# A change to a kernel

A Trainium2 kernel in raw Bass. Each change is traced through the code before it is run; then its result is given, and at the end why.

## The inputs

From the reference program:

~~~python
kernel_name = 'mk_decoder_preln_d2_seqx_r8_765c23'
~~~

The reference program's inputs, by name, type and shape:

~~~text
x: float32 [16, 64, 128]
ctx_1024: float32 [16, 64, 128]
fside_BxSx4_0: float32 [16, 64, 4]
L0_attn_Wr: float32 [1024, 128]
L0_attn_br: float32 [1024]
L0_attn_Wk: float32 [1024, 128]
L0_attn_bk: float32 [1024]
L0_attn_Wv: float32 [1024, 128]
L0_attn_bv: float32 [1024]
L0_attn_Wo: float32 [128, 1024]
L0_attn_bo: float32 [128]
L0_attn_time_decay: float32 [1024]
L0_attn_U: float32 [1024]
L0_xattn_Wq: float32 [1024, 128]
L0_xattn_bq: float32 [1024]
L0_xattn_Wk: float32 [1024, 128]
L0_xattn_bk: float32 [1024]
L0_xattn_Wv: float32 [1024, 128]
L0_xattn_bv: float32 [1024]
L0_xattn_Wo: float32 [128, 1024]
L0_xattn_bo: float32 [128]
L0_xattn_Wg: float32 [16, 8]
L0_xattn_bg: float32 [16]
L0_ffn_w_gate: float32 [384, 128]
L0_ffn_w_up: float32 [384, 128]
L0_ffn_w_down: float32 [128, 384]
L1_attn_W_qkv: float32 [128, 384]
L1_attn_b_qkv: float32 [384]
L1_xattn_Wq: float32 [128, 16, 8]
L1_xattn_Wk: float32 [128, 16, 8]
L1_xattn_Wv: float32 [128, 16, 8]
L1_xattn_Wo: float32 [16, 8, 128]
L1_ffn_rhs: float32 [128, 128]
~~~

## The kernel

This version passes the check below. Parts that the changes do not touch are left out, as marked.

~~~python
import math
from contextlib import ExitStack
import numpy as np
import concourse.bass as bass
from concourse import mybir
F32 = mybir.dt.float32
BF16 = mybir.dt.bfloat16
ALU = mybir.AluOpType
ACT = mybir.ActivationFunctionType
AX = mybir.AxisListType
P = 128
B, S, D = 16, 64, 128
TOK = B * S
HALF = TOK // 2
TILES = TOK // P
H = 16
NCH = 8
HID = 3
BLK = 32
LN_EPS = 1e-5
MAGIC = 12582912.0
QMAX16 = 32767.0
TWO_PI_HI = 6.28125
TWO_PI_LO = 2.0 * math.pi - 6.28125
PI_IN = 3.141592
CONST_COLS = dict(ident=128, mean=128, t_rem=64, scan_mask=512, head_mask=8, half_mask=2, q_delta=16, pick=135, j_mask=8, phase=1, low=1, high=1,
                  turn=1)
PAR_COLS = dict(br=8, bk=8, bv=8, td=8, u=8, bo=1, xbq=8, xbk=8, xbv=8, xbo=1, bg=2, wg=16, abq=1, abk=1, abv=16,
                box_n=128)
def offsets(cols):
    at, found = 0, {}
    for name, n in cols.items():
        found[name] = (at, at + n)
        at += n
    return found, at
CONST_AT, CONST_N = offsets(CONST_COLS)
PAR_AT, PAR_N = offsets(PAR_COLS)
class Semaphores:
    pass
def build_program(nc, xT, ctxT, boxes, rkvo, par_in, const_in, xw_in, ffn_in, l1_in, out, g_scratch):
    with ExitStack() as ctx:
        def sb(name, shape, dt=F32):
            return ctx.enter_context(nc.sbuf_tensor(name, shape, dt))
        def sem(name):
            return ctx.enter_context(nc.semaphore(name))
        pA, pB, pC, pD = (ctx.enter_context(nc.psum_tensor(n, [P, 1024], F32)) for n in ("pA", "pB", "pC", "pD"))
# ... lines 47 to 49 left out
        xn = sb("xn", [P, TOK])
# ... lines 51 to 59 left out
        der = sb("der", [P, 40])
# ... lines 61 to 64 left out
        def c(name):
            a, b = CONST_AT[name]
            return const[:, a:b]
        def p(name, i=None, n=1):
            a, b = PAR_AT[name]
            return par[:, a:b] if i is None else par[:, bass.ds(a + i, n)]
        ident, mean_w = c("ident"), c("mean")
        def carver(arena):
            at = [0]
            def carve(n):
                at[0] += n
                assert at[0] <= arena.shape[1], at[0]
                return arena[:, at[0] - n:at[0]]
            return carve
# ... lines 79 to 117 left out
        xb1 = [cl(P) for _ in range(2)]
        q1 = [cl(2 * P).rearrange("p (b g n) -> p b g n", b=2, g=2) for _ in range(2)]
        km1 = [cl(8 * P).rearrange("p (h t) -> p h t", h=8) for _ in range(2)]
# ... lines 121 to 141 left out
        s.const_in = sem("const_in")
# ... lines 143 to 150 left out
        s.wo_in1 = sem("wo_in1")
        s.g_out = sem("g_out")
        s.g_in0 = sem("g_in0")
        s.g_in = sem("g_in")
        s.ctx_in0 = sem("ctx_in0")
        s.ctx_in1 = sem("ctx_in1")
        s.out_out = sem("out_out")
        s.consts_set = sem("consts_set")
        s.par_set = sem("par_set")
        s.bd_zero = sem("bd_zero")
        s.dve_step = sem("dve_step")
        s.box_a = sem("box_a")
        s.box_b = sem("box_b")
        s.box_wh_abs = sem("box_wh_abs")
        s.box_wh_ln = sem("box_wh_ln")
        s.box_wh = sem("box_wh")
        s.box_f = sem("box_f")
        s.box_abs = sem("box_abs")
        s.box_ln = sem("box_ln")
# ... lines 170 to 184 left out
        s.ln_done = sem("ln_done")
# ... lines 186 to 247 left out
        s.xb_done = sem("xb_done")
        s.a_qk = sem("a_qk")
        s.a_q = sem("a_q")
        s.a_kd = sem("a_kd")
        s.a_vp = sem("a_vp")
        s.a_v = sem("a_v")
        s.a_s = sem("a_s")
# ... lines 255 to 293 left out
        def var_bank(n, h):
            return half(pC if n == 2 else pB, h)
        def half(t, h):
            return t[:, h * HALF:(h + 1) * HALF]
        def heads(t, n=H):
            return t.rearrange("p (h k) -> p h k", h=n)
        def cols(t, n):
            return t.unsqueeze(2).to_broadcast([t.shape[0], t.shape[1], n])
        def rows(t, n):
            return t.unsqueeze(1).to_broadcast([t.shape[0], n, t.shape[1]])
        def o_place(cc):
            return (pD, 130 * cc) if cc < 3 else (pD, 512 + 130 * (cc - 3)) if cc < 6 else (pB, 512 + 130 * (cc - 6))
        block = ctx.enter_context(nc.Block())
        def run_steps(eng, step):
            step(0, 0, True, True, False, False)
            step(1, 1, True, True, True, False)
            with eng.Fori(2, TILES - 3, 2) as t:
                step(t, 0, True, True, True, True)
                step(t + 1, 1, True, True, True, True)
            step(TILES - 2, 0, True, True, True, True)
            step(TILES - 1, 1, False, True, True, True)
            step(TILES, 0, False, False, True, True)
            step(TILES + 1, 1, False, False, False, True)
        def run_tiles(eng, step):
            step(0, 0, False, True)
            with eng.Fori(1, TILES - 2, 2) as t:
                step(t, 1, True, True)
                step(t + 1, 0, True, True)
            step(TILES - 1, 1, True, False)
        def run_chunks(eng, step):
            for n in range(4):
                step(n, n // 2, n % 2, n // 2 % 2, True, n > 0, n)
            with eng.Fori(2, NCH - 1, 2) as ch:
                for j in range(4):
                    step(2 * ch + j, ch + j // 2, j % 2, j // 2 % 2, True, True, 99)
            step(2 * NCH, NCH, 0, 0, False, True, 99)
        @block.sync
        def _(sp):
            for h in range(2):
                sp.dma_start(half(x, h), half(xT, h)).then_inc(s.x_in[h], 16)
            sp.dma_start(const[:], const_in).then_inc(s.const_in, 16)
            sp.dma_start(par[:], par_in).then_inc(s.par_in, 16)
            for i in range(4):
                sp.dma_start(raw_m[32 * i:32 * i + 32, :], boxes[i % 2].partition_broadcast(32)).then_inc(s.boxes_in, 16)
            for j in range(2):
                sp.dma_start(w_rkv[j], rkvo[j, :, 0:384]).then_inc(w_in[j], 16)
                sp.dma_start(w_o[j], rkvo[j, :, 384:512]).then_inc(wo_in[j], 16)
            sp.dma_start(xw[:], xw_in).then_inc(s.xw_in, 16)
            for j in range(2):
                sp.dma_start(ctx_b[j], ctxT[:, j * P:(j + 1) * P]).then_inc(ctx_in[j], 16)
            sp.dma_start(ffn_w[:], ffn_in).then_inc(s.ffn_in, 16)
            sp.dma_start(l1w[:], l1_in).then_inc(s.l1_in, 16)
            def weights_rkv(ch, j):
                sp.wait_ge(s.r_psum, 2 * (ch + j) - 2)
                sp.dma_start(w_rkv[j], rkvo[bass.ds(ch + j, 1), :, 0:384].rearrange("o p n -> p (o n)")).then_inc(w_in[j], 16)
            def weights_o(ch, j):
                sp.wait_ge(s.o_acc, 2 * (ch + j) - 2)
                sp.dma_start(w_o[j], rkvo[bass.ds(ch + j, 1), :, 384:512].rearrange("o p n -> p (o n)")).then_inc(wo_in[j], 16)
            with sp.Fori(2, NCH - 1, 2) as ch:
                for j in range(2):
                    weights_rkv(ch, j)
                    weights_o(ch, j)
            for hd in range(H):
                if hd % 8 == 0:
                    sp.wait_ge(s.g_log, 5 + hd)
                sp.dma_start(g_scratch.rearrange("(b o q) (h m) -> h q (b o) m", o=4, q=16, m=S)[hd],
                             g_sb[16 * (hd % 8):16 * (hd % 8) + 16, 4096 * (hd // 8):4096 * (hd // 8) + 4096]
                             .rearrange("p (k m) -> p k m", m=S)).then_inc(s.g_out, 16)
            sp.wait_ge(s.g_out, 16 * 16)
            by_tile = g_scratch.rearrange("(t p) k -> p t k", p=P)
            sp.dma_start(logg[:, 0:1], by_tile[:, 0:1]).then_inc(s.g_in0, 16)
            sp.dma_start(logg[:, 1:TILES], by_tile[:, 1:TILES]).then_inc(s.g_in, 16)
            with sp.Fori(2, TILES - 1, 2) as t:
                for j in range(2):
                    sp.wait_ge(s.vx_psum, t + j - 1)
                    sp.dma_start(ctx_b[j], ctxT[:, bass.ds((t + j) * P, P)]).then_inc(ctx_in[j], 16)
            sp.wait_ge(s.a_vp, TILES)
            for j in range(2):
                sp.dma_start(xb1[j], ctxT[:, j * P:(j + 1) * P]).then_inc(ctx1_in[j], 16)
            with sp.Fori(2, TILES - 1, 2) as t:
                for j in range(2):
                    sp.wait_ge(s.a_vp, TILES + t + j - 1)
                    sp.dma_start(xb1[j], ctxT[:, bass.ds((t + j) * P, P)]).then_inc(ctx1_in[j], 16)
            for h in range(2):
                sp.wait_ge(s.t_y, h + 1)
                sp.dma_start(out.rearrange("(t p) d -> p t d", p=P)[:, 4 * h:4 * h + 4, :],
                             half(yo, h).rearrange("p (t d) -> p t d", d=D)).then_inc(s.out_out, 16)
            sp.wait_ge(s.out_out, 32)
        @block.tensor
        def _(pe):
            def mm(o, l, r, start=True, stop=True, **kw):
                return nc.tensor.matmul(o, l, r, start=start, stop=stop, **kw)
            def ln_mean(n, h):
                mm(half(pA, h), mean_w, half(x, h)).then_inc(s.ln_mean, 1)
            def ln_var(n, h):
                pe.wait_ge(s.ln_sq, 2 * n + h + 1)
                mm(var_bank(n, h), mean_w, half(sq, h)).then_inc(s.ln_var, 1)
# ... lines 391 to 402 left out
            def x_q(t):
                for cc in range(NCH):
                    last = mm(pA[:, cc * P:(cc + 1) * P], wq[:, cc * P:(cc + 1) * P], xn[:, bass.ds(t * P, P)])
                last.then_inc(s.q_psum, 1)
            def x_k(t, u):
                pe.wait_ge(ctx_in[u], 8 * t + 16 - 8 * u)
                for cc in range(NCH):
                    last = mm(pC[:, cc * P:(cc + 1) * P], wk[:, cc * P:(cc + 1) * P], ctx_b[u])
                last.then_inc(s.kx_psum, 1)
            def x_v(t, u):
                pe.wait_ge(s.kx_done, 2 * t + 2)
                for sl in range(2):
                    last = mm(half(pC, sl), ctx_b[u], wv[:, 512 * sl:512 * sl + 512])
                last.then_inc(s.vx_psum, 1)
            def box_product(first, end):
                pe.wait_ge(s.gw_set, 1)
                for n in range(first, end):
                    cc, j = n // 8, n % 8
                    if n in (0, 4):
                        pe.wait_ge(s.box_sin, 1 + n // 4)
                    if n >= 2:
                        pe.wait_ge(s.g_relu, n - 1)
                    mm(half(pD, n % 2), turns[:, cc * P:(cc + 1) * P], feat[:, j * HALF:(j + 1) * HALF])\
                        .then_inc(s.g_psum, 1)
# ... lines 427 to 473 left out
            def x_out_transposed(t, u):
                pe.wait_ge(s.on_done, t + 1)
                for cc in range(NCH):
                    last = nc.tensor.transpose(pB[:, cc * P:(cc + 1) * P], on_x[u][:, cc * P:(cc + 1) * P], ident)
                last.then_inc(s.to_psum, 1)
            def x_wo(t, u):
                pe.wait_ge(s.ot_done, t + 1)
                for cc in range(NCH):
                    last = mm(pD[:, 0:P], wo[:, cc * P:(cc + 1) * P], ot_x[u][:, cc, :], start=cc == 0, stop=cc == NCH - 1)
                last.then_inc(s.wo_psum, 1)
# ... lines 484 to 532 left out
            pe.wait_ge(s.ln_xc, 4)
            pe.wait_ge(s.ln_done, 3)
            x_q(0)
            pe.wait_ge(s.ln_done, 4)
            pe.wait_ge(s.ln_ln, 4)
            run_tiles(pe, xattn)
# ... lines 539 to 545 left out
            def spread_max(n):
                pe.wait_ge(s.f_amax, n + 1)
                mm(pD[:, 512:640], mean_w, f_diag).then_inc(s.f_bc, 1)
            spread_max(0)
            pe.wait_ge(s.f_q3, 1)
# ... lines 551 to 569 left out
            def attention(base, cross):
                wq1, wk1, wv1 = ((l1w[:, (3 * cross + i) * P:(3 * cross + i + 1) * P]) for i in range(3))
                def project(t, u, first):
                    n = base + t
                    if cross:
                        pe.wait_ge(ctx1_in[u], 8 * t + 16 - 8 * u)
                    else:
                        pe.wait_ge(s.xb_done, t + 1)
                    if not first:
                        pe.wait_ge(s.a_q, 2 * n)
                        pe.wait_ge(s.a_kd, n)
                        pe.wait_ge(s.a_v, 4 * n)
                    mm(pC[:, 512:640], wq1, xn[:, bass.ds(t * P, P)])
                    mm(pC[:, 640:768], wk1, xb1[u]).then_inc(s.a_qk, 1)
                    mm(pC[:, 0:P], xb1[u], wv1).then_inc(s.a_vp, 1)
                def step(t, u, nxt, now, prev, prev2):
                    v, n = 1 - u, base + t
                    static = isinstance(t, int)
                    if now:
                        pe.wait_ge(s.a_q, 2 * n + 2)
                        pe.wait_ge(s.a_kd, n + 1)
                        for b in range(2):
                            if not static or n >= 1:
                                pe.wait_ge(s.a_sd, 2 * n - 1 + b)
                            mm(half(pA, b), q1[u][:, b, :, :].rearrange("p g n -> p (g n)"),
                               km1[u][:, :, 64 * b:64 * b + 64]).then_inc(s.a_s, 1)
                    if prev2 and cross:
                        pe.wait_ge(s.a_on, n - 1)
                        if not static or t >= 3:
                            pe.wait_ge(s.a_x, n - 2)
                        nc.tensor.transpose(pD[:, 0:P], on1[u], ident).then_inc(s.a_to, 1)
                    if static and t == TILES + 1 and not cross:
                        ln_var(4, 0)
                    if prev:
                        pe.wait_ge(s.a_pt, 2 * n)
                        pe.wait_ge(s.a_v, 4 * n)
                        if not static or n >= 2:
                            pe.wait_ge(s.a_on, n - 1)
                        for b in range(2):
                            for g in range(2):
                                for cc in range(4):
                                    last = mm(pD[64 * b:64 * b + 64, 512 + 72 * g + 18 * cc:512 + 72 * g + 18 * cc + 18],
                                              pt1[v][:, 4 * b + cc, 64 * g:64 * g + 64], v1[v][b][:, 4 * g + cc, :, :])
                        last.then_inc(s.a_o, 1)
                    if static and t == TILES and not cross:
                        pe.wait_ge(s.a_x, 4)
                        ln_mean(4, 0)
                    if nxt:
                        project(t + 1, v, False)
                    if prev2 and cross:
                        pe.wait_ge(s.a_ot, t - 1)
                        mm(pD[:, P:2 * P], l1w[:, 6 * P:7 * P], ot1[u]).then_inc(s.a_wo, 1)
                    if prev2 and not cross:
                        pe.wait_ge(s.a_om, n - 1)
                        if not static or t >= 3:
                            pe.wait_ge(s.a_x, n - 2)
                        for d in range(8):
                            last = mm(pD[:, 0:P], c("pick")[:, 7 - d:7 - d + P],
                                      om1[u][:, d, :, :].rearrange("p j h -> p (j h)"), start=d == 0, stop=d == 7)
                        last.then_inc(s.a_to, 1)
                    if now:
                        for b in range(2):
                            pe.wait_ge(s.a_sd, 2 * n + 1 + b)
                            if not static or n >= 1:
                                pe.wait_ge(s.a_pt, 2 * n - 1 + b)
                            for cc in range(4 * b, 4 * b + 4):
                                last = nc.tensor.transpose(pB[:, cc * P:(cc + 1) * P], s1[u][:, cc * P:(cc + 1) * P],
                                                           ident)
                            last.then_inc(s.a_tp, 1)
                    if static and cross and t < 2:
                        last_weights(t)
                    if static and cross and t == TILES:
                        tokens_first(0)
# ... lines 643 to 647 left out
            for h in range(2):
                ln_var(3, h)
            pe.wait_ge(s.ln_done, 7)
            def tokens_first(h):
                for j in range(4 * h, 4 * h + 4):
                    last = nc.tensor.transpose(pA[:, j * P:(j + 1) * P], x[:, j * P:(j + 1) * P], ident)
                last.then_inc(s.t_x, 1)
            def last_weights(t):
                if t == 0:
                    nc.tensor.transpose(pD[:, 2 * P:3 * P], l1w[:, 7 * P:8 * P], ident).then_inc(s.r_t, 1)
                else:
                    pe.wait_ge(s.r_q, 1)
                    nc.tensor.transpose(pD[:, 3 * P:3 * P + 64].bitcast(BF16), r8T[:], ident16[:]).then_inc(s.r_qs, 1)
                    pe.wait_ge(s.r_dg, 1)
                    mm(pD[:, 2 * P:3 * P], mean_w, r_diag).then_inc(s.r_row_p, 1)
                    pe.wait_ge(s.r_row_s, 1)
            step, project = attention(0, 0)
# ... lines 665 to 692 left out
        def _(act):
            def ln_square(n, h):
                act.wait_ge(s.ln_xc, 2 * n + h + 1)
                nc.scalar.activation(half(sq, h), half(xc, h), ACT.Square).then_inc(s.ln_sq, 1)
            def ln_rstd(n, h):
                act.wait_ge(s.ln_var, 2 * n + h + 1)
                nc.scalar.activation(half(sq, h), var_bank(n, h), ACT.Ln, bias=eps[:]).then_inc(s.ln_ln, 1)
                act.wait_ge(s.ln_ln, 2 * n + h + 1)
                nc.scalar.activation(half(sq, h), half(sq, h), ACT.Exp, scale=-0.5).then_inc(s.ln_rstd, 1)
            def layer_norm(n):
                for h in range(2):
                    ln_square(n, h)
                for h in range(2):
                    ln_rstd(n, h)
            TABLES = "natural_log_exp_and_others"
# ... lines 708 to 716 left out
            def side(t, h):
                return t[:, 2048 * h:2048 * h + 2048]
# ... lines 719 to 742 left out
            def log_g(columns):
                act.wait_ge(s.g_relu, 16)
                nc.scalar.activation(g_sb[:, columns], g_sb[:, columns], ACT.Ln, bias=der[:, 28:29]).then_inc(s.g_log, 1)
            act.wait_ge(s.par_set, 5)
            def rwkv(n, ch, h, u, front, back, n_static):
                if front:
# ... lines 749 to 751 left out
                    if n_static >= 2:
                        act.wait_ge(s.sume_done, n - 1)
                    nc.scalar.activation(e_sh[h][:, 1:HALF + 1], z_sb[h], ACT.Exp, bias=p("bk", ch)).then_inc(s.e_done, 1)
                    act.wait_ge(s.par_set, 5)
                    act.wait_ge(s.k_psum, n1)
# ... lines 757 to 761 left out
                if back:
                    act.wait_ge(s.d_done, n)
                    nc.scalar.activation(er[1 - h], er[1 - h], ACT.Ln).then_inc(s.d_log, 1)
                    act.wait_ge(s.d_log, n)
                    nc.scalar.activation(er[1 - h], er[1 - h], ACT.Exp, scale=-1.0).then_inc(s.d_inv, 1)
                if front:
                    act.wait_ge(s.par_set, 5)
# ... lines 769 to 773 left out
                if n_static < 3:
                    for k in (range(0, 4), range(4, 10), range(10, 16))[n_static]:
                        act.wait_ge(s.g_psum, k + 1)
                        nc.scalar.activation(g_sb[:, k * HALF:(k + 1) * HALF], half(pD, k % 2), ACT.Relu,
                                             bias=der[:, 26 + k // 8:27 + k // 8]).then_inc(s.g_relu, 1)
                if n_static == 3:
                    log_g(slice(0, 2048))
# ... lines 781 to 783 left out
            def x_values(t, u):
                act.wait_ge(s.vx_psum, t + 1)
                for b in range(2):
                    for sl in range(2):
                        nc.scalar.activation(v_bd[u][b][64 * sl:64 * sl + 64, :, sl, 0:64],
                                             pC[64 * b:64 * b + 64, 512 * sl:512 * sl + 512]
                                             .rearrange("p (c d) -> p c d", c=NCH), ACT.Copy).then_inc(s.vx_done, 1)
            def x_out(t, u):
                act.wait_ge(s.to_psum, t + 1)
                nc.scalar.activation(ot_x[u].rearrange("p c t -> p (c t)"), pB[:, :], ACT.Copy).then_inc(s.ot_done, 1)
            def xattn(t, u, prev, nxt):
                if prev:
                    x_out(t - 1, 1 - u)
                act.wait_ge(s.t_psum, t + 1)
                nc.scalar.activation(pt_x[u].rearrange("p c t -> p (c t)"), pB[:, :], ACT.Exp).then_inc(s.pt_done, 1)
                if nxt:
                    if prev:
                        act.wait_ge(s.o_psum, t)
                    x_values(t + 1, 1 - u)
# ... lines 803 to 812 left out
            nc.scalar.activation(ffn_wT[:, 0:1024], pC[:, :], ACT.Copy)
            nc.scalar.activation(ffn_wT[:, 1024:1152], pA[:, 512:640], ACT.Copy).then_inc(s.w_done, 1)
            ln_square(2, 0)
            ln_rstd(2, 0)
# ... lines 817 to 823 left out
                    act.wait_ge(s.h_psum, 2 * HID * k + j + 1)
                    nc.scalar.activation((gate, up)[k][:, j * HALF:(j + 1) * HALF], banks[j], ACT.Copy)\
                        .then_inc(s.h_done, 1)
            act.wait_ge(s.f_q3, 2)
            for i in range(2):
                nc.scalar.activation(sig[:, 1536 * i:1536 * i + 1536], gate[:, 1536 * i:1536 * i + 1536], ACT.Sigmoid,
                                     scale=small[:, 10:11]).then_inc(s.h_sig, 1)
            nc.scalar.preload_act_table_set(TABLES)
            def attention(base, cross):
                def values(t, u, static_n):
                    n = base + t
                    act.wait_ge(s.a_ones, 12)
                    act.wait_ge(s.a_vp, n + 1)
                    if static_n is None or static_n >= 2:
                        act.wait_ge(s.a_o, n - 1)
                    for b in range(2):
                        for sl in range(2):
                            nc.scalar.activation(v1[u][b][64 * sl:64 * sl + 64, :, sl, 0:8],
                                                 pC[64 * b:64 * b + 64, 0:P].rearrange("p (c s d) -> p c s d", c=8, s=2)
                                                 [:, :, sl, :], ACT.Copy).then_inc(s.a_v, 1)
                def step(t, u, nxt, now, prev, prev2):
                    v, n = 1 - u, base + t
                    if prev2 and cross:
                        act.wait_ge(s.a_to, n - 1)
                        nc.scalar.activation(ot1[u], pD[:, 0:P], ACT.Copy).then_inc(s.a_ot, 1)
                    if nxt:
                        values(t + 1, v, base + t + 1 if isinstance(t, int) else None)
                    if isinstance(t, int) and t == TILES and cross:
                        act.wait_ge(s.t_x, 1)
                        nc.scalar.activation(half(xt, 0), half(pA, 0), ACT.Copy).then_inc(s.t_xs, 1)
                        act.wait_ge(s.t_xc, 1)
                        nc.scalar.activation(half(sqt, 0), half(xct, 0), ACT.Square).then_inc(s.t_sq, 1)
                    if isinstance(t, int) and t == TILES + 1 and not cross:
                        ln_square(4, 0)
                        ln_rstd(4, 0)
                    if now:
                        for b in range(2):
                            act.wait_ge(s.a_tp, 2 * n + 1 + b)
                            nc.scalar.activation(pt1[u][:, 4 * b:4 * b + 4, :].rearrange("p c t -> p (c t)"), half(pB, b),
                                                 ACT.Exp).then_inc(s.a_pt, 1)
                return step, values
            layer_norm(3)
            step, values = attention(0, 0)
            values(0, 0, 0)
            run_steps(act, step)
            ln_square(4, 1)
            step, values = attention(TILES, 1)
            values(0, 0, TILES)
            ln_rstd(4, 1)
            run_steps(act, step)
            def rstd_of_tokens(h):
                st = small[:, 128 + 8 * h:132 + 8 * h]
                act.wait_ge(s.t_ss, h + 1)
                nc.scalar.activation(st, st, ACT.Ln, bias=eps[:], scale=1.0 / D).then_inc(s.t_ln, 1)
                act.wait_ge(s.t_ln, h + 1)
                nc.scalar.activation(st, st, ACT.Exp, scale=-0.5).then_inc(s.t_rs, 1)
            rstd_of_tokens(0)
            act.wait_ge(s.t_x, 2)
            nc.scalar.activation(half(xt, 1), half(pA, 1), ACT.Copy).then_inc(s.t_xs, 1)
            act.wait_ge(s.t_xc, 2)
            nc.scalar.activation(half(sqt, 1), half(xct, 1), ACT.Square).then_inc(s.t_sq, 1)
            rstd_of_tokens(1)
            for h in range(2):
                act.wait_ge(s.t_qT, h + 1)
                nc.scalar.activation(half(q8T, h), half(pB, h).bitcast(BF16)[:, 0:HALF], ACT.Copy).then_inc(s.t_qTs, 1)
        @block.gpsimd
        def _(pool):
            g = nc.gpsimd
            g.memset(eps[:], LN_EPS)
            g.memset(der[:, 28:29], 1e-6).then_inc(s.consts_set, 1)
            g.memset(xnp[:, :, 0:1], 0.0)
            g.memset(xnp[:, :, S + 1:S + 2], 0.0)
# ... lines 896 to 901 left out
            n_wh = small_n[64:128, 0:64].rearrange("p (b o) -> p b o", b=B).unsqueeze(3).to_broadcast([64, B, 4, S])
            pool.wait_ge(s.consts_set, 2)
            pool.wait_ge(s.box_wh_ln, 2)
            g.tensor_tensor(f4[64:128], n_wh, m_wh, ALU.subtract).then_inc(s.box_wh, 1)
            def rwkv(n, ch, h, u, front, back, n_static):
                if not front:
                    return
                pool.wait_ge(s.e_clip, n + 1)
                pool.wait_ge(s.sume_done, n + 1)
                g.tensor_tensor(sum_e[h], sum_e[h], eu[h], ALU.add).then_inc(s.b_done, 1)
                pool.wait_ge(s.ev_done, n + 1)
                pool.wait_ge(s.sumev_done, n + 1)
                g.tensor_tensor(sum_ev[h], sum_ev[h], euv[h], ALU.add).then_inc(s.a_done, 1)
            run_chunks(pool, rwkv)
            pool.wait_ge(s.g_psum, 16)
            for u in range(2):
                g.memset(k_bd[u].rearrange("p c s t -> p (c s t)"), 0.0).then_inc(s.ones_set, 1)
                for b in range(2):
                    g.memset(v_bd[u][b].rearrange("p c s d -> p (c s d)"), 0.0).then_inc(s.ones_set, 1)
                pool.wait_ge(s.ones_set, 3 * u + 3)
                for b in range(2):
                    for sl in range(2):
                        g.memset(v_bd[u][b][64 * sl:64 * sl + 64, :, sl, 64:65], 1.0).then_inc(s.bd_zero, 1)
                pool.wait_ge(s.bd_zero, 4 * u + 4)
            w3 = ffn_w[:].rearrange("p (k i) -> p k i", i=BLK)
            t3 = wq_t.rearrange("p (k i) -> p k i", i=BLK)
            pool.wait_ge(s.w_s, 1)
            g.tensor_tensor(t3, w3, cols(wq_r, BLK), ALU.mult).then_inc(s.w_n, 1)
            pool.wait_ge(s.w_n, 1)
            g.tensor_scalar(wq_t, wq_t, MAGIC, MAGIC, ALU.add, ALU.subtract).then_inc(s.w_r, 1)
            pool.wait_ge(s.w_r, 1)
            g.tensor_scalar(wq_t, wq_t, 7.0, -8.0, ALU.min, ALU.max).then_inc(s.w_c, 1)
            pool.wait_ge(s.w_c, 1)
            g.tensor_tensor(t3, t3, cols(wq_s, BLK), ALU.mult).then_inc(s.w_q, 1)
            pool.wait_ge(s.x3_done, 2)
            for u in range(2):
                for b in range(2):
                    g.memset(v1[u][b].rearrange("p c s d -> p (c s d)"), 0.0).then_inc(s.a_ones, 1)
            pool.wait_ge(s.a_ones, 4)
            for u in range(2):
                for b in range(2):
                    for sl in range(2):
                        g.memset(v1[u][b][64 * sl:64 * sl + 64, :, sl, 8:9], 1.0).then_inc(s.a_ones, 1)
            pool.wait_ge(s.a_ones, 12)
            def copy_tile(t, u, static):
                if static and t == 1:
                    pool.wait_ge(s.ln_done, 8)
                if not static or t >= 2:
                    pool.wait_ge(s.a_vp, t - 1)
                g.tensor_copy(xb1[u], xn[:, bass.ds(t * P, P)]).then_inc(s.xb_done, 1)
            def step(t, u, nxt, now, prev, prev2):
                if nxt:
                    copy_tile(t + 1, 1 - u, isinstance(t, int))
                if prev:
                    pool.wait_ge(s.a_on, t)
                    if not isinstance(t, int) or t >= 3:
                        pool.wait_ge(s.a_to, t - 2)
                    g.tensor_tensor(om1[1 - u], on1[1 - u].rearrange("p (h d) -> p d h", d=8).unsqueeze(2)
                                    .to_broadcast([P, 8, 8, H]),
                                    c("j_mask").unsqueeze(1).unsqueeze(3).to_broadcast([P, 8, 8, H]), ALU.mult)\
                        .then_inc(s.a_om, 1)
            pool.wait_ge(s.ln_done, 7)
            copy_tile(0, 0, True)
            run_steps(pool, step)
        @block.vector
        def _(dve):
            v_ = nc.vector
            linked = [0]
            def link(ins):
                linked[0] += 1
                ins.then_inc(s.dve_step, 1)
                dve.wait_ge(s.dve_step, linked[0])
            def ln_centre(n, h):
                dve.wait_ge(s.ln_mean, 2 * n + h + 1)
                v_.tensor_tensor(half(xc, h), half(x, h), half(pA, h), ALU.subtract).then_inc(s.ln_xc, 1)
            def ln_scale(n, h):
                dve.wait_ge(s.ln_rstd, 2 * n + h + 1)
                o, a, b = half(xn, h), half(xc, h), half(sq, h)
                if n == 0:
                    o, a, b = (xnp[:, 8 * h:8 * h + 8, 1:S + 1], *(t.rearrange("p (b s) -> p b s", s=S) for t in (a, b)))
                v_.tensor_tensor(o, a, b, ALU.mult).then_inc(s.ln_done, 1)
            def layer_norm(n):
                for h in range(2):
                    ln_centre(n, h)
                for h in range(2):
                    ln_scale(n, h)
# ... lines 988 to 991 left out
            for h in range(2):
                dve.wait_ge(s.ln_done, h + 1)
                prev = xnp[:, 8 * h:8 * h + 8, 0:S]
                for i in range(3):
# ... lines 996 to 1022 left out
                v_.tensor_tensor(f4[:, bs], f4[:, bs], iv[0:64, bs].unsqueeze(3).to_broadcast([64, 8, 4, S]), ALU.mult)\
                    .then_inc(s.box_q, 1)
            def side(t, h):
                return t[:, 2048 * h:2048 * h + 2048]
            for h in range(2):
                dve.wait_ge(s.box_abs, h + 1)
                v_.tensor_scalar(side(feat[0:64], h), side(feat[0:64], h), 0.001, None, ALU.max).then_inc(s.box_b1, 1)
            v_.tensor_scalar(der[:, 0:8], p("td"), 0.0, -1.0, ALU.max, ALU.mult).then_inc(s.par_set, 1)
            v_.tensor_tensor(der[:, 8:16], p("u"), p("bk"), ALU.add).then_inc(s.par_set, 1)
            v_.tensor_scalar(der[:, 16:24], p("br"), -1.0, None, ALU.mult).then_inc(s.par_set, 1)
            dve.wait_ge(s.bo2_psum, 1)
            v_.tensor_scalar(der[:, 24:25], pC[:, 0:1], p("xbo"), None, ALU.add).then_inc(s.bo2_done, 1)
            v_.tensor_scalar(der[:, 26:28], p("bg"), -1e-6, None, ALU.add).then_inc(s.par_set, 1)
            dve.wait_ge(s.const_in, 16)
            v_.tensor_copy(ident16[:], ident).then_inc(s.par_set, 1)
            for h in range(2):
                f, k = side(feat, h), side(turns, h)
                dve.wait_ge(s.box_t, h + 1)
                link(v_.tensor_scalar(k, k, MAGIC, MAGIC, ALU.add, ALU.subtract))
                dve.wait_ge(s.box_f, h + 1)
                link(v_.scalar_tensor_tensor(f, k, -TWO_PI_HI, f, ALU.mult, ALU.add))
                link(v_.scalar_tensor_tensor(f, k, -TWO_PI_LO, f, ALU.mult, ALU.add))
                v_.tensor_scalar(f, f, c("low"), c("high"), ALU.max, ALU.min).then_inc(s.box_cl, 1)
            v_.tensor_tensor(turns[:, 0:256].rearrange("p (h q) -> p h q", h=H), cols(p("wg"), 16),
                             rows(c("q_delta"), H), ALU.mult).then_inc(s.gw_set, 1)
            dve.wait_ge(s.par_set, 5)
            t_rem = rows(c("t_rem"), 8)
# ... lines 1050 to 1095 left out
            def x_queries(t, u):
                dve.wait_ge(s.q_psum, t + 1)
                for k in range(2):
                    v_.tensor_tensor(q_x[u][:, 4 * k:4 * k + 4, :], half(pA, k).rearrange("p (c t) -> p c t", c=4),
                                     cols(p("xbq")[:, 4 * k:4 * k + 4], P), ALU.add).then_inc(s.q_done, 1)
            def x_keys(t, u):
                dve.wait_ge(s.kx_psum, t + 1)
                for sl in range(2):
                    r = slice(64 * sl, 64 * sl + 64)
                    v_.tensor_tensor(k_bd[u][r, :, sl, :], pC[r, :].rearrange("p (c t) -> p c t", c=NCH),
                                     cols(p("xbk"), P)[r], ALU.add).then_inc(s.kx_done, 1)
            def x_norm(t, u):
                dve.wait_ge(s.o_psum, t + 1)
# ... lines 1109 to 1120 left out
            def x_residual(t):
                dve.wait_ge(s.wo_psum, t + 1)
                xs = x[:, bass.ds(t * P, P)]
                v_.scalar_tensor_tensor(xs, pD[:, 0:P], der[:, 24:25], xs, ALU.add, ALU.add).then_inc(s.x2_done, 1)
# ... lines 1125 to 1168 left out
            def amax(src, column=0):
                return v_.tensor_reduce(small[:, column:column + 1], src, axis=AX.X, op=ALU.max, apply_absolute_value=True)
            def scale_of(n, parts, factor, base):
                if parts > 1:
                    link(v_.tensor_reduce(small[:, 0:1], small[:, 0:parts], axis=AX.X, op=ALU.max))
# ... lines 1174 to 1187 left out
            for h in range(2):
                dve.wait_ge(s.ln_done, 5 + h)
                last = amax(half(xn, h), h)
            link(last)
# ... lines 1192 to 1195 left out
            def piece_maxima(src, done):
                for j in range(2 * HID):
                    dve.wait_ge(s.h_done, done + j + 1)
                    last = amax(src[:, j * HALF:(j + 1) * HALF], j)
                link(last)
# ... lines 1201 to 1223 left out
            for h in range(2):
                o = g3[:, :, h * HALF:(h + 1) * HALF]
                link(v_.tensor_scalar(o, o, use, MAGIC, ALU.mult, ALU.add))
                v_.tensor_scalar(o, o, MAGIC, s_o, ALU.subtract, ALU.mult).then_inc(s.h_o, 1)
            for h in range(2):
                dve.wait_ge(s.h_psum, 4 * HID + h + 1)
                v_.tensor_tensor(half(x, h), half(x, h), half(pA, h), ALU.add).then_inc(s.x3_done, 1)
            dve.wait_ge(s.x3_done, 2)
            def attention(base, cross):
                def queries_keys(t, u):
                    n = base + t
                    dve.wait_ge(s.a_qk, n + 1)
                    q = pC[:, 512:640].rearrange("p (b n) -> p b n", b=2)
                    k = rows(pC[:, 640:768], 8)
                    for gg in range(2):
                        mask = c("half_mask")[:, gg:gg + 1]
                        if cross:
                            v_.tensor_scalar(q1[u][:, :, gg, :], q, 8.0 ** -0.5, mask, ALU.mult, ALU.mult).then_inc(s.a_q, 1)
                        else:
                            v_.tensor_scalar(q1[u][:, :, gg, :], q, p("abq"), mask, ALU.add, ALU.mult).then_inc(s.a_q, 1)
                    masks = cols(c("head_mask"), P)
                    if cross:
                        v_.tensor_tensor(km1[u], k, masks, ALU.mult).then_inc(s.a_kd, 1)
                    else:
                        v_.scalar_tensor_tensor(km1[u], k, p("abk"), masks, ALU.add, ALU.mult).then_inc(s.a_kd, 1)
                def step(t, u, nxt, now, prev, prev2):
                    v, n = 1 - u, base + t
                    if now:
                        for b in range(2):
                            mx = small[:, 112 + 8 * b:120 + 8 * b]
                            dve.wait_ge(s.a_s, 2 * n + 1 + b)
                            v_.tensor_reduce(mx, heads(half(pA, b), 8), axis=AX.X, op=ALU.max).then_inc(s.a_max, 1)
                            dve.wait_ge(s.a_max, 2 * n + 1 + b)
                            v_.tensor_tensor(heads(half(s1[u], b), 8), heads(half(pA, b), 8), cols(mx, S), ALU.subtract)\
                                .then_inc(s.a_sd, 1)
                    if nxt:
                        queries_keys(t + 1, v)
                    if prev:
                        dve.wait_ge(s.a_o, n)
                        if not isinstance(t, int) or t >= 3:
                            dve.wait_ge(s.a_to, n - 2) if cross else dve.wait_ge(s.a_om, n - 2)
                        o = pD[:, 512:512 + 9 * H].rearrange("p (h d) -> p h d", d=9)
                        inv = small[:, 96:112]
                        v_.reciprocal(inv.unsqueeze(2), o[:, :, 8:9]).then_inc(s.a_oinv, 1)
                        dve.wait_ge(s.a_oinv, n)
                        v_.tensor_tensor(on1[v].rearrange("p (h d) -> p h d", h=H), o[:, :, 0:8], cols(inv, 8),
                                         ALU.mult).then_inc(s.a_on, 1)
                    if prev2:
                        xs = x[:, bass.ds((t - 2) * P, P)]
                        if cross:
                            dve.wait_ge(s.a_wo, t - 1)
                            v_.tensor_tensor(xs, xs, pD[:, P:2 * P], ALU.add).then_inc(s.a_x, 1)
                        else:
                            dve.wait_ge(s.a_to, n - 1)
                            xs = xs.rearrange("p (b h o) -> p b o h", b=2, h=H)
                            v_.tensor_tensor(xs, xs, pD[:, 0:P].rearrange("p (b o h) -> p b o h", b=2, o=4),
                                             ALU.add).then_inc(s.a_x, 1)
                    if isinstance(t, int) and not cross and t >= TILES:
                        ln_centre(4, 0) if t == TILES else ln_scale(4, 0)
                    if isinstance(t, int) and cross and t < 2:
                        last_weights(t)
                    if isinstance(t, int) and cross and t == TILES:
                        centre_tokens(0)
                        measure_tokens(0)
                return step, queries_keys
            def last_weights(t):
                if t == 0:
                    ra, inv, wide = (small[:, i:i + 1] for i in (160, 161, 162))
                    dve.wait_ge(s.r_t, 1)
                    link(v_.tensor_copy(rT, pD[:, 2 * P:3 * P]))
                    link(v_.tensor_reduce(ra, rT, axis=AX.X, op=ALU.max, apply_absolute_value=True))
                    link(v_.tensor_scalar(ra, ra, 1e-12, 1.0 / 127.0, ALU.max, ALU.mult))
                    link(v_.reciprocal(inv, ra))
                    link(v_.tensor_scalar(wide, ra, 128.0, None, ALU.mult))
                    link(v_.tensor_scalar(rT, rT, inv, MAGIC, ALU.mult, ALU.add))
                    v_.tensor_scalar(r_diag, ident, wide, None, ALU.mult).then_inc(s.r_dg, 1)
                    link(v_.tensor_scalar(rT, rT, MAGIC, 127.0, ALU.subtract, ALU.min))
                    v_.tensor_scalar(r8T[:], rT, -127.0, None, ALU.max).then_inc(s.r_q, 1)
                else:
                    dve.wait_ge(s.r_qs, 1)
                    dve.wait_ge(s.r_row_p, 1)
                    v_.tensor_copy(r8[:], pD[:, 3 * P:3 * P + 64].bitcast(BF16))
                    v_.tensor_copy(r_row, pD[:, 2 * P:3 * P]).then_inc(s.r_row_s, 1)
            def tiles4(t, h):
                return half(t, h).rearrange("p (t d) -> p t d", d=D)
            def centre_tokens(h):
                mu = small[:, 192 + 8 * h:196 + 8 * h]
                dve.wait_ge(s.t_xs, h + 1)
                link(v_.tensor_reduce(mu, tiles4(xt, h), axis=AX.X, op=ALU.add))
                link(v_.tensor_scalar(mu, mu, 1.0 / D, None, ALU.mult))
                v_.tensor_tensor(tiles4(xct, h), tiles4(xt, h), cols(mu, D), ALU.subtract).then_inc(s.t_xc, 1)
                dve.wait_ge(s.t_xc, h + 1)
            def token_columns(h):
                return [small[:, i + 8 * h:i + 8 * h + 4] for i in (128, 208, 224)]
            def measure_tokens(h):
                st, am, _ = token_columns(h)
                v_.tensor_reduce(am, tiles4(xct, h), axis=AX.X, op=ALU.max, apply_absolute_value=True)
                dve.wait_ge(s.t_sq, h + 1)
                v_.tensor_reduce(st, tiles4(sqt, h), axis=AX.X, op=ALU.add).then_inc(s.t_ss, 1)
                dve.wait_ge(s.t_ss, h + 1)
            layer_norm(3)
            x_h = x[:].rearrange("p (b h o) -> p b h o", b=B, h=H)
            link(v_.tensor_tensor(x_h, x_h, p("abv").unsqueeze(1).unsqueeze(3).to_broadcast([P, B, H, 4]), ALU.add))
            step, queries_keys = attention(0, 0)
            queries_keys(0, 0)
            run_steps(dve, step)
            dve.wait_ge(s.a_x, TILES)
            ln_centre(4, 1)
            step, queries_keys = attention(TILES, 1)
            queries_keys(0, 0)
            ln_scale(4, 1)
            run_steps(dve, step)
            def quantise_tokens(h):
                st, am, inv = token_columns(h)
                dve.wait_ge(s.t_rs, h + 1)
                link(v_.tensor_tensor(am, am, st, ALU.mult))
                link(v_.tensor_scalar(am, am, 1e-12, 1.0 / 127.0, ALU.max, ALU.mult))
                link(v_.reciprocal(inv, am))
                link(v_.tensor_tensor(inv, inv, st, ALU.mult))
                link(v_.tensor_tensor(tiles4(xct, h), tiles4(xct, h), cols(inv, D), ALU.mult))
                link(v_.tensor_scalar(half(xct, h), half(xct, h), MAGIC, MAGIC, ALU.add, ALU.subtract))
                v_.tensor_scalar(half(q8, h), half(xct, h), 127.0, -127.0, ALU.min, ALU.max).then_inc(s.t_q3, 1)
            def output(h):
                dve.wait_ge(s.t_mm, h + 1)
                am = token_columns(h)[1]
                for j in range(4):
                    tile = slice((4 * h + j) * P, (4 * h + j + 1) * P)
                    last = v_.scalar_tensor_tensor(yo[:, tile], pD[:, tile], am[:, j:j + 1], r_row, ALU.mult, ALU.mult)
                link(last)
                v_.tensor_tensor(half(yo, h), half(yo, h), half(xt, h), ALU.add).then_inc(s.t_y, 1)
# ... lines 1354 to 1359 left out
def constants():
    q = np.arange(P)
    found = dict(
        ident=np.eye(P),
        mean=np.full((P, P), 1.0 / D),
        t_rem=np.tile(S - 1.0 - np.arange(S), (P, 1)),
        scan_mask=np.tile(np.arange(HALF) % S != 0, (P, 1)),
        head_mask=q[:, None] // 8 % 8 == np.arange(8)[None],
# ... lines 1368 to 1377 left out
def kernel(**inputs):
# ... lines 1379 to 1381 left out
    def chunked(v):
        return v.reshape(-1, P).T
# ... lines 1384 to 1389 left out
    par = dict(
# ... lines 1391 to 1397 left out
        abv=np.tile(a["L1_attn_b_qkv"][2 * P:].reshape(H, 8).T, (16, 1)),
# ... lines 1399 to 1415 left out
    args = [nc.dram_tensor(k, v.shape, F32, kind="ExternalInput").ap() for k, v in arrays.items()]
    out = nc.dram_tensor("out", (TOK, D), F32, kind="ExternalOutput").ap()
    g_scratch = nc.dram_tensor("g_scratch", (TOK, 1024), F32, kind="Internal").ap()
# ... lines 1419 to 1422 left out
~~~

## The check

Each version is built for the chip and then run in the instruction-level simulator with its race detector on. The run must end, and the outputs must be finite and agree with the reference within bounds. A version can fail by a data race, a semaphore race, a deadlock, NaN or inf, wrong values, a read of memory that it has not written, or a refusal by the build. The simulator fills memory that was never written with NaN and refuses most reads of bytes that still belong to an earlier tile.

## Change 1, to the kernel above

~~~diff
--- before.py
+++ after.py
@@ -157,6 +157,7 @@
         s.out_out = sem("out_out")
         s.consts_set = sem("consts_set")
         s.par_set = sem("par_set")
+        s.abk_set = sem("abk_set")
         s.bd_zero = sem("bd_zero")
         s.dve_step = sem("dve_step")
         s.box_a = sem("box_a")
@@ -580,7 +581,7 @@
                         pe.wait_ge(s.a_kd, n)
                         pe.wait_ge(s.a_v, 4 * n)
                     mm(pC[:, 512:640], wq1, xn[:, bass.ds(t * P, P)])
-                    mm(pC[:, 640:768], wk1, xb1[u]).then_inc(s.a_qk, 1)
+                    mm(pC[:, P:2 * P], wk1, xb1[u]).then_inc(s.a_qk, 1)
                     mm(pC[:, 0:P], xb1[u], wv1).then_inc(s.a_vp, 1)
                 def step(t, u, nxt, now, prev, prev2):
                     v, n = 1 - u, base + t
@@ -830,6 +831,25 @@
                                      scale=small[:, 10:11]).then_inc(s.h_sig, 1)
             nc.scalar.preload_act_table_set(TABLES)
             def attention(base, cross):
+                def copy_tile(t, u, static):
+                    if cross:
+                        return
+                    if static and t < 2:
+                        act.wait_ge(s.ln_done, 7 + t)
+                    if not static or t >= 2:
+                        act.wait_ge(s.a_vp, t - 1)
+                    nc.scalar.activation(xb1[u], xn[:, bass.ds(t * P, P)], ACT.Copy).then_inc(s.xb_done, 1)
+                def keys(t, u, static_n):
+                    n = base + t
+                    act.wait_ge(s.a_vp, n + 1)
+                    if static_n is None or static_n >= 2:
+                        act.wait_ge(s.a_s, 2 * n - 2)
+                    act.wait_ge(s.abk_set, 1)
+                    for h in range(8):
+                        last = nc.scalar.activation(km1[u][:, h, :], pC[:, P:2 * P], ACT.Identity,
+                                                    scale=c("head_mask")[:, h:h + 1],
+                                                    bias=0.0 if cross else der[:, 32 + h:33 + h])
+                    last.then_inc(s.a_kd, 1)
                 def values(t, u, static_n):
                     n = base + t
                     act.wait_ge(s.a_ones, 12)
@@ -847,6 +867,8 @@
                         act.wait_ge(s.a_to, n - 1)
                         nc.scalar.activation(ot1[u], pD[:, 0:P], ACT.Copy).then_inc(s.a_ot, 1)
                     if nxt:
+                        copy_tile(t + 1, v, isinstance(t, int))
+                        keys(t + 1, v, base + t + 1 if isinstance(t, int) else None)
                         values(t + 1, v, base + t + 1 if isinstance(t, int) else None)
                     if isinstance(t, int) and t == TILES and cross:
                         act.wait_ge(s.t_x, 1)
@@ -861,13 +883,16 @@
                             act.wait_ge(s.a_tp, 2 * n + 1 + b)
                             nc.scalar.activation(pt1[u][:, 4 * b:4 * b + 4, :].rearrange("p c t -> p (c t)"), half(pB, b),
                                                  ACT.Exp).then_inc(s.a_pt, 1)
-                return step, values
+                return step, copy_tile, keys, values
             layer_norm(3)
-            step, values = attention(0, 0)
+            step, copy_tile, keys, values = attention(0, 0)
+            copy_tile(0, 0, True)
+            keys(0, 0, 0)
             values(0, 0, 0)
             run_steps(act, step)
             ln_square(4, 1)
-            step, values = attention(TILES, 1)
+            step, copy_tile, keys, values = attention(TILES, 1)
+            keys(0, 0, TILES)
             values(0, 0, TILES)
             ln_rstd(4, 1)
             run_steps(act, step)
@@ -943,15 +968,7 @@
                     for sl in range(2):
                         g.memset(v1[u][b][64 * sl:64 * sl + 64, :, sl, 8:9], 1.0).then_inc(s.a_ones, 1)
             pool.wait_ge(s.a_ones, 12)
-            def copy_tile(t, u, static):
-                if static and t == 1:
-                    pool.wait_ge(s.ln_done, 8)
-                if not static or t >= 2:
-                    pool.wait_ge(s.a_vp, t - 1)
-                g.tensor_copy(xb1[u], xn[:, bass.ds(t * P, P)]).then_inc(s.xb_done, 1)
             def step(t, u, nxt, now, prev, prev2):
-                if nxt:
-                    copy_tile(t + 1, 1 - u, isinstance(t, int))
                 if prev:
                     pool.wait_ge(s.a_on, t)
                     if not isinstance(t, int) or t >= 3:
@@ -960,8 +977,6 @@
                                     .to_broadcast([P, 8, 8, H]),
                                     c("j_mask").unsqueeze(1).unsqueeze(3).to_broadcast([P, 8, 8, H]), ALU.mult)\
                         .then_inc(s.a_om, 1)
-            pool.wait_ge(s.ln_done, 7)
-            copy_tile(0, 0, True)
             run_steps(pool, step)
         @block.vector
         def _(dve):
@@ -1029,9 +1044,11 @@
                 v_.tensor_scalar(side(feat[0:64], h), side(feat[0:64], h), 0.001, None, ALU.max).then_inc(s.box_b1, 1)
             v_.tensor_scalar(der[:, 0:8], p("td"), 0.0, -1.0, ALU.max, ALU.mult).then_inc(s.par_set, 1)
             v_.tensor_tensor(der[:, 8:16], p("u"), p("bk"), ALU.add).then_inc(s.par_set, 1)
+            dve.wait_ge(s.const_in, 16)
             v_.tensor_scalar(der[:, 16:24], p("br"), -1.0, None, ALU.mult).then_inc(s.par_set, 1)
             dve.wait_ge(s.bo2_psum, 1)
             v_.tensor_scalar(der[:, 24:25], pC[:, 0:1], p("xbo"), None, ALU.add).then_inc(s.bo2_done, 1)
+            v_.tensor_tensor(der[:, 32:40], c("head_mask"), p("abk").to_broadcast([P, 8]), ALU.mult).then_inc(s.abk_set, 1)
             v_.tensor_scalar(der[:, 26:28], p("bg"), -1e-6, None, ALU.add).then_inc(s.par_set, 1)
             dve.wait_ge(s.const_in, 16)
             v_.tensor_copy(ident16[:], ident).then_inc(s.par_set, 1)
@@ -1230,22 +1247,16 @@
                 v_.tensor_tensor(half(x, h), half(x, h), half(pA, h), ALU.add).then_inc(s.x3_done, 1)
             dve.wait_ge(s.x3_done, 2)
             def attention(base, cross):
-                def queries_keys(t, u):
+                def queries(t, u):
                     n = base + t
                     dve.wait_ge(s.a_qk, n + 1)
                     q = pC[:, 512:640].rearrange("p (b n) -> p b n", b=2)
-                    k = rows(pC[:, 640:768], 8)
                     for gg in range(2):
                         mask = c("half_mask")[:, gg:gg + 1]
                         if cross:
                             v_.tensor_scalar(q1[u][:, :, gg, :], q, 8.0 ** -0.5, mask, ALU.mult, ALU.mult).then_inc(s.a_q, 1)
                         else:
                             v_.tensor_scalar(q1[u][:, :, gg, :], q, p("abq"), mask, ALU.add, ALU.mult).then_inc(s.a_q, 1)
-                    masks = cols(c("head_mask"), P)
-                    if cross:
-                        v_.tensor_tensor(km1[u], k, masks, ALU.mult).then_inc(s.a_kd, 1)
-                    else:
-                        v_.scalar_tensor_tensor(km1[u], k, p("abk"), masks, ALU.add, ALU.mult).then_inc(s.a_kd, 1)
                 def step(t, u, nxt, now, prev, prev2):
                     v, n = 1 - u, base + t
                     if now:
@@ -1257,7 +1268,7 @@
                             v_.tensor_tensor(heads(half(s1[u], b), 8), heads(half(pA, b), 8), cols(mx, S), ALU.subtract)\
                                 .then_inc(s.a_sd, 1)
                     if nxt:
-                        queries_keys(t + 1, v)
+                        queries(t + 1, v)
                     if prev:
                         dve.wait_ge(s.a_o, n)
                         if not isinstance(t, int) or t >= 3:
@@ -1285,7 +1296,7 @@
                     if isinstance(t, int) and cross and t == TILES:
                         centre_tokens(0)
                         measure_tokens(0)
-                return step, queries_keys
+                return step, queries
             def last_weights(t):
                 if t == 0:
                     ra, inv, wide = (small[:, i:i + 1] for i in (160, 161, 162))
@@ -1324,13 +1335,13 @@
             layer_norm(3)
             x_h = x[:].rearrange("p (b h o) -> p b h o", b=B, h=H)
             link(v_.tensor_tensor(x_h, x_h, p("abv").unsqueeze(1).unsqueeze(3).to_broadcast([P, B, H, 4]), ALU.add))
-            step, queries_keys = attention(0, 0)
-            queries_keys(0, 0)
+            step, queries = attention(0, 0)
+            queries(0, 0)
             run_steps(dve, step)
             dve.wait_ge(s.a_x, TILES)
             ln_centre(4, 1)
-            step, queries_keys = attention(TILES, 1)
-            queries_keys(0, 0)
+            step, queries = attention(TILES, 1)
+            queries(0, 0)
             ln_scale(4, 1)
             run_steps(dve, step)
             def quantise_tokens(h):
~~~

### Trace

1. The hunks, in order.
- New semaphore `abk_set`.
- PE: the key projection moves from `pC[:, 640:768]` to `pC[:, P:2 * P]`. `pC` is 1024 fp32 per partition, two banks of 512, so keys move from bank 1 into bank 0 beside the values at `0:P`. Queries stay at 512:640.
- ACT: new `copy_tile` (writes `xb1`, increments `xb_done`) and `keys` (eight activations into `km1`, one `a_kd`), called in `step` and in both preambles.
- Pool: loses `copy_tile` and its `ln_done` waits.
- DVE prologue: an early `const_in` wait, and a write of `der[:, 32:40]` with `abk_set`.
- DVE attention: `queries_keys` becomes `queries`, without the key part.

2. Shared bank 0. PE issues q, k (`a_qk`), v (`a_vp`). Could the v matmul collide with a key reader? `keys` waits `a_vp >= n + 1`, not `a_qk`, so ACT enters bank 0 only after v has completed. DVE, released by `a_qk`, reads only bank 1. The Trainium skill's PSUM page says a first matmul clears has-written bits over the bank, not data. Both k and v are single start/stop matmuls on disjoint columns, so v leaves the key data intact.

3. Could the next projection overwrite bank 0 under ACT? `project` for tile n waits `a_q >= 2 * n`, `a_kd >= n`, `a_v >= 4 * n`. For n=1 that is 2, 1, 4: one tile's queries, keys and values. For n=8 (cross, first, if called with first False) it is 16, 8, 32. The single `a_kd` sits on the eighth activation; the skill describes ScalarE as a strict FIFO, so the seven before it are covered. The first base projection comes after `pe.wait_ge(s.ln_done, 7)`; v already went into bank 0 there, under the same waits. Its call lies in left-out lines.

4. `km1` reuse. `keys` for n waits `a_s >= 2 * n - 2` when n>=2. For n=2: 2, both score matmuls of tile 0, the last readers of `km1[0]`. For n=5 in the loop: 8, tiles 0 to 3. For n=8: 14, tiles 0 to 6; slot 0 last held tile 6. For n=9, 16 covers tile 7. The consumer waits `a_kd >= n + 1` before the scores. Both directions are ordered.

5. `xb1` reuse. `copy_tile` waits `ln_done` 7 for tile 0 and 8 for tile 1; `layer_norm(3)` raises the count to 7 and 8, with tiles 0 to 3 in half 0 and 4 to 7 in half 1. Tile 2 waits `a_vp >= 1`, tile 7 waits 6: the tile two back has finished its last read, v. PE waits `xb_done >= t + 1`, now raised by ACT alone. In cross the function returns, and SP's DMA into `xb1` waits `a_vp >= TILES`. The later `ln_scale(4, ...)` on `xn` follows the attention results through `a_x`, so the copies are finished.

6. Does ACT now block itself? Base preamble: `layer_norm(3)` precedes `copy_tile(0, 0, True)`, so DVE has the rstd values for `ln_done` 7. The copy gives `xb_done` 1, PE projects, `a_vp` 1 releases `keys` and `values`. Step 0: ACT copies tile 1 and waits `a_vp` 2. PE needs `a_q` 2 and `a_kd` 1, issues scores, then projects tile 1 before its `pB` transposes. ACT's wait is therefore met before it needs `a_tp`.

7. Step 1: ACT's `keys(2)` needs `a_vp` 3 and `a_s` 2. PE has `a_q` 4, `a_kd` 2, does scores, needs `a_pt` 2 (ACT, step 0) and `a_v` 4, raises `a_o` 1, then projects tile 2 with `a_v` 8. `values(2)` needs `a_o` 1, already raised. Steps 2 to 5 repeat this; step 6 projects tile 7 and step 7 has `nxt` False. No cycle appears.

8. Cross start. ACT does `ln_square(4, 1)`, then `keys(0, 0, TILES)` on `a_vp >= 9`, exactly what `values` awaited before `ln_rstd(4, 1)` in the passing order. The added `a_s` 14 is long met. DVE does `queries` before `ln_scale(4, 1)`, needing only `a_qk`. In later cross steps ACT waits `a_to` first; PE emits that transpose before its projection, and its score matmuls need keys made one ACT step earlier. Lines between the PE phases are left out, but ACT's added waits follow ones it already made.

9. The arithmetic. Identity gives `scale * in + bias`: mask·k + mask·abk in base, equal to the old (k + abk)·mask; in cross, bias 0.0 gives mask·k as before. Input is PSUM fp32, output SBUF, scale and bias `[P, 1]` columns: legal ScalarE operands. The skill describes identity as a cheap function available in every table set, so the preloaded set needs no change.

10. Who writes `head_mask` and `der[:, 32:40]` before ACT reads them? DVE waits `const_in` 16 before the product, then increments `abk_set`; ACT waits it before its first key activation. That carries the constants DMA too. `p("abk")` is in `par`, already read by the preceding `der` writes. `der` is `[P, 40]`, so 32:40 fits. Do other writers use it? Printed uses end at column 28; all five `par_set` increments are visible and miss it. A use in left-out lines cannot be judged. The early wait depends only on an SP load with no compute condition.

11. Removed orderings. Pool's `om1` write still follows `a_on >= t`, which is later than `ln_done` 7. `q1` slots: step t waits `a_s` 2n+2 before `queries(t + 1)`, so tile n-1's reads are over. Did DVE's own order protect the arena under `km1`? ACT's first `km1` write follows `a_vp` 1, behind PE's `ln_done` 7, which follows DVE's `x3_done` 2 and the FFN's last matmuls. Closed.

12. No fault follows from the printed lines. The riskiest new access is ACT reading keys in the bank that v is written to, closed by `act.wait_ge(s.a_vp, n + 1)` and PE's `a_kd`/`a_v` waits. The remaining doubt is a hidden use of `der[:, 32:40]`. The forecast is a pass.

Verdict before the run: it passes the check (chance of passing: 88 in 100).

### Result

The version passed the check.

## Why change 1 passed

A near version failed with a data race:

~~~text
PsumBankConflict: PSUM bank conflict (core 0): Activation READ(pC) and the earlier PE WRITE(pC) both use PSUM bank 4, partitions 0-31, and nothing orders them: the earlier instruction is PE instruction #733 and engine Activation is only synchronized with PE instructions through #732.
Prior Instruction I-825 :  PE Matmult out=[dt.float32@pC_set:[[1024, 128], [1, 128]]] in=[dt.float32@l1w_set+256:[[1024, 128], [1, 128]], dt.float32@arena_b_set:[[13000, 128], [1, 128]]] start_tensor_calc=True stop_tensor_calc=True tile_size=(128, 128) tile_position=(0, 0)  update:S[a_vp]++1
[cut]
~~~

From that version to this one:

~~~diff
--- before.py
+++ after.py
@@ -842,5 +842,5 @@
                 def keys(t, u, static_n):
                     n = base + t
-                    act.wait_ge(s.a_qk, n + 1)
+                    act.wait_ge(s.a_vp, n + 1)
                     if static_n is None or static_n >= 2:
                         act.wait_ge(s.a_s, 2 * n - 2)
~~~

The easiest place to break was `pC` bank sharing. The change moves keys to `pC[:, P:2 * P]`, beside the values at `pC[:, 0:P]`, and PE issues the value matmul straight after the key matmul.

`act.wait_ge(s.a_vp, n + 1)` in `keys` keeps ACT out until the value matmul has completed. On the other side, `project` waits `a_kd >= n` and `a_v >= 4 * n` before tile n writes the bank again. Both directions are ordered.

The near version waited on `a_qk`, which the key matmul raises. Its message names an Activation read of `pC` against PE instruction #733, whose update is `a_vp` (the value matmul), with Activation synchronized only through #732, likely the key matmul. The columns are disjoint, yet the message faults the shared bank.

The Trainium skill's PSUM page gives the same rule: two engines on one bank and quadrant collide even at disjoint columns. A chip run of the near version is not run; that page says colliding reads mostly return wrong data. Before the change keys were in `pC[:, 640:768]`, the other bank, so DVE could read them after `a_qk`.

The trace in hindsight. The forecast was right. Step 2 decided it: it asked whether the value matmul could meet a key reader and closed that with the `a_vp` wait, exactly the line in which the near version differs. Step 3 closed the reverse direction; its counts for n=1 (2, 1, 4) and n=8 (16, 8, 32) recount correctly.

One detail of step 1 is false: it has both new ACT functions called in both preambles, but `copy_tile` is called only in the base preamble, and the cross preamble calls `keys(0, 0, TILES)` alone. Nothing rests on it. Step 3's first projection call, step 8's lines between PE phases, step 10's possible other use of `der[:, 32:40]` and step 11's earlier arena tenants rest partly on left-out lines. The pass settles those doubts for the checker only.

To carry over. When a matmul output moves into another PSUM bank, check that every reader waits for the last PE write to that bank, not just for the matmul that produced its own columns, and that the next write waits for every reader.
